# A change to a kernel

A Trainium2 kernel in raw Bass. Each change is traced through the code before it is run; then its result is given, and at the end why.

## The inputs

The reference program's inputs, by name, type and shape:

~~~text
x: float32 [2, 1024, 256]
ctx_1024: float32 [2, 77, 256]
mask_BxS2_if1: int32 [2, 77]
L0_attn_qW: float32 [4, 64, 64]
L0_attn_qb: float32 [4, 64]
L0_attn_kW: float32 [4, 64, 64]
L0_attn_kb: float32 [4, 64]
L0_attn_vW: float32 [4, 64, 64]
L0_attn_vb: float32 [4, 64]
L0_attn_oW: float32 [4, 64, 64]
L0_attn_ob: float32 [4, 64]
L0_attn_J: float32 [256]
L0_xattn_W0: float32 [256, 256]
L0_xattn_W1: float32 [256, 256]
L0_ffn_w1: float32 [8, 256, 1024]
L0_ffn_b1: float32 [8, 1024]
L0_ffn_w2: float32 [8, 1024, 256]
L0_ffn_b2: float32 [8, 256]
L1_attn_A_param: float32 [256]
L1_attn_B_vec: float32 [256]
L1_attn_C_vec: float32 [256]
L1_attn_D_vec: float32 [256]
L1_attn_W_proj: float32 [256, 256]
L1_attn_b_proj: float32 [256]
L1_attn_gamma: float32 [256]
L1_attn_beta: float32 [256]
L1_xattn_Wq: float32 [256, 256]
L1_xattn_bq: float32 [256]
L1_xattn_Wk: float32 [256, 256]
L1_xattn_bk: float32 [256]
L1_xattn_Wv: float32 [256, 256]
L1_xattn_bv: float32 [256]
L1_xattn_Wo: float32 [256, 256]
L1_xattn_bo: float32 [256]
L1_ffn_w_gate: float32 [768, 256]
L1_ffn_w_up: float32 [768, 256]
L1_ffn_w_down: float32 [256, 768]
~~~

## The kernel

This version passes the check below. Parts that the changes do not touch are left out, as marked.

~~~python
from contextlib import ExitStack
import concourse.bass as bass
import numpy as np
from concourse import mybir
F32 = mybir.dt.float32
F16 = mybir.dt.float16
BF16 = mybir.dt.bfloat16
I16 = mybir.dt.int16
U16 = mybir.dt.uint16
I32 = mybir.dt.int32
ACT = mybir.ActivationFunctionType
ALU = mybir.AluOpType
# ... lines 13 to 15 left out
B, L, D = 2, 1024, 256
T = B * L // P
TB = T // B
KD = D // P
H, DH = 16, 16
NP = H // 2
UN = B * NP
NQ = 4
DQ = D // NQ
# ... lines 25 to 35 left out
QK_UP = 64.0
# ... lines 37 to 39 left out
NEGATIVE = {(1, 0), (2, 0), (3, 0), (2, 1), (3, 2), (1, 3)}
# ... lines 41 to 52 left out
HT = 13
SPREAD = {2: (0, 0), 4: (1, 0), 6: (0, 1), 8: (1, 1), 11: (0, 2), 13: (1, 2)}
UX = T * KD
AHEAD = 3
OWN_SUMS = (2, 3, 4, 5, 6, 9, 13, 14)
NCR = NC5 + 1
DIVIDED_AT = (0, 1)
HP = HC // 2
W2 = 2 * DH
P_AT = (0, P, 2 * P, 3 * P, HC * LC - P)
OVER = HP * P - P_AT[HP]
REPEATED = max(at % LC for at in P_AT) + P
V_BANK = (7, 6)
V_AT = (0, KD * W2, KD * W2 + 2 * KD * W2, KD * W2 + 4 * KD * W2, KD * W2 + 6 * KD * W2)
V_PAIRS = ((0, 1), (0, 2), (1, 3), (2, 4), (3, 4))
def value_cut(k, c, pair):
    lo, hi = V_PAIRS[c]
    at = V_AT[c] + W2 * ((hi - lo) * k + pair - lo)
    return slice(at, at + W2)
VALUES_IN = {None: (6, slice(0, 512)), 0: (6, slice(0, 256)), 1: (2, slice(256, 512))}
XA_LN = {8: (LN_DN[5],), 11: (LN_DN[6],), 14: (LN_DN[7],), 17: (LN_E,), 23: (LN_E + 1,), 30: (LN_E + 2,)}
RSQRT_SEED = 0x5F3759DF
PROJ_BANK = ((6, 7), (6, 7), (5, 7), (6, 7))
Y_BANK = (4, 5, 4, 5, 4, 5, 4, 6)
MATRICES = (1, 2, 0)
WQ_AT = {UX - 2: (0, 1), UX - 1: (2,)}
# ... lines 79 to 85 stand in the diff
X_TOP_AT = 3
UI_PARTS = ((0, slice(0, 512)), (0, slice(512, 1024)), (0, slice(1024, T * P)), (1, slice(0, 1024)), (1, slice(1024, T * P))) \
    + tuple((c, slice(0, T * P)) for c in range(2, IC))
FINAL = ((0, 4), (4, 4), (8, 4), (12, 2), (14, 1), (15, 1))
FINAL_AT = (0, 0, 0, 0, 2, 3)
LAST_BANK = 4
def decoder(nc, a, out):
    w_kept = nc.dram_tensor("w_kept", (P, 18, D), F32, kind="Internal").ap()
    with ExitStack() as ctx:
        sems = {}
        def sem(name):
            if name not in sems:
                sems[name] = ctx.enter_context(nc.semaphore(name))
            return sems[name]
        WORDS = 53200
        arena = ctx.enter_context(nc.sbuf_tensor("arena", [P, WORDS], F32))
        PS = ctx.enter_context(nc.psum_tensor("banks", [P, 8, 512], F32))
        class Bump:
            def __init__(self, at, end):
                self.at, self.end = at, end
            def __call__(self, *shape, dt=F32):
                n = int(np.prod(shape))
                words = n if dt in (F32, I32) else (n + 1) // 2
                v = arena[:, self.at:self.at + words]
                self.at += words
# ... lines 111 to 123 left out
        qeps = keep(1)
# ... lines 125 to 134 left out
        ec = keep(1)
# ... lines 136 to 143 left out
        Wq4 = low(KD, 4, D)
        bq4 = low(4, D)
        wraw = low(4, NQ, DQ)
        braw = low(4, NQ, DQ)
# ... lines 148 to 164 left out
        Gm = l0x(B, LC)
        keepm = l0x(B * LC)
        maskb = l0x(B, LC, dt=BF16)
        ones_b = l0x(P, dt=BF16)
        l0x_late = Bump(10120, 13120)
        A0 = 13120
        SIZE = WORDS - A0
        def at(off, end=SIZE):
            return Bump(A0 + off, A0 + end)
        ring = at(0, 16384)
        W1r, W2r = [], []
        for _ in range(4):
            W1r.append(ring(KD, FF))
            W2r.append(ring(FT, D))
        att = at(8192)
        OSB = att(UN, 512)
        QKH = att(2, UN, TB, 2, 2 * DH, dt=F16)
        VV = att(UN, TB, 2 * DH)
        QS = [att(TB, 2, 4, DH, dt=F16) for _ in range(2)]
        KS = [att(TB, 2, 4, DH, dt=F16) for _ in range(2)]
        QT = [att(L, dt=F16) for _ in range(2)]
        KT = [att(L, dt=F16) for _ in range(2)]
        PT = [att(2, 2, 512) for _ in range(2)]
        PT.append(Bump(8072, 10120)(2, 2, 512))
        VS = [att(TB, 2, 32) for _ in range(2)]
# ... lines 190 to 195 stand in the diff
        qk_sb = {t: waiting[t - TB] if TB <= t < HT else ringed[t % 3] for t in range(T)}
        bias_sign = OSB[0:NQ, 0].rearrange("p (o n) -> p o n", o=NQ)
        bias_raw = OSB[0:NQ, 6, 0:D]
        sq = [prj(2 * D) for _ in range(2)]
        qn = [prj(2, NQ, DQ) for _ in range(2)]
        n2 = [prj(2, DQ) for _ in range(2)]
        nrm = [prj(2, DQ) for _ in range(2)]
        a5 = at(16384, 20480)
        ATT = [a5(2, D) for _ in range(2)]
        OT = [a5(2, KD, P) for _ in range(2)]
        rden = [a5(NP, 4) for _ in range(2)]
        a6 = at(16384, 16384 + 8 * 256)
        ATT0 = [a6(2, D) for _ in range(2)]
        OT0 = a6(2, KD, P)
        rden0 = a6(4, 4)
        mid = at(16384, 24576)
        hT = [mid(FT, TE * P) for _ in range(2)]
        b2b = mid(E, D)
        l1raw = [mid(KD, D) for _ in range(4)]
        XT = at(24576)(KD, T * P)
        zz = at(28672)
        ms = at(12288, 16384)
        memT = ms(T * P)
        memE = zz(T, LC)
        ctxR = zz(B, KD, REPEATED)
# ... lines 221 to 260 left out
        f1 = at(0)
        UF = f1(IC, T * P)
        GF = f1(IC, T * P)
        f2 = at(24576)
        ui = f2(IC, T * P, dt=I16)
        gi = f2(IC, T * P, dt=I16)
        si = [f2(T * P, dt=U16) for _ in range(2)]
        ones_row = l0x_late(P)
        top_parts = l0x_late(len(UI_PARTS))
        spent = Bump(5000, 5000 + 2 * KD * I1)(T * P)
        f4 = at(24576 + IC * T * P)
        g_signed = [f4(IC, P, dt=I16) for _ in range(4)]
        u_signed = [f4(IC, P, dt=I16) for _ in range(4)]
        xf = a["x"].rearrange("b s d -> (b s) d").rearrange("(t p) d -> p t d", p=P)
        of = out.rearrange("b s d -> (b s) d").rearrange("(t p) d -> p t d", p=P)
        def row(ap1d):
            return ap1d.rearrange("(a n) -> a n", a=1)
        def bank(n, dt=F32):
            v = PS[:, n, :]
            return v if dt == F32 else v.bitcast(dt)
        block = ctx.enter_context(nc.Block())
        sgn = lambda c, o: -1.0 if (c, o) in NEGATIVE else 1.0
        @block.sync
        def _(sp):
            for g in range(G4):
# ... lines 286 to 292 stand in the diff
            sp.dma_start(vraw[0:E * FT], a["L0_ffn_b1"].rearrange("e (k p) -> (e k) p", p=P)).then_inc(sem("vec_in"), 16)
            for i, w in enumerate(("attn_A_param", "attn_B_vec", "attn_C_vec", "attn_D_vec", "xattn_bq", "xattn_bk")):
                sp.dma_start(vraw[E * FT + KD * i:E * FT + KD * i + KD], a["L1_" + w].rearrange("(k p) -> k p", p=P)).then_inc(sem("vec_in"), 16)
            for i in range(2):
                sp.dma_start(Wmem[:, i], a[f"L0_xattn_W{i}"].rearrange("(k p) d -> p k d", p=P)).then_inc(sem("mem_in"), 16)
            sp.dma_start(keepm.bitcast(I32), a["mask_BxS2_if1"].rearrange("b l -> (b l)").rearrange("(a n) -> a n", a=1)
                         .to_broadcast([P, B * LC])).then_inc(sem("mem_in"), 16)
            def load_expert(e):
                sp.dma_start(W1r[e % 4], a["L0_ffn_w1"][e].rearrange("(k p) f -> p k f", p=P)).then_inc(sem(f"w1_in{e % 4}"), 16)
                sp.dma_start(W2r[e % 4], a["L0_ffn_w2"][e].rearrange("(k p) f -> p k f", p=P)).then_inc(sem(f"w2_in{e % 4}"), 16)
            sp.dma_start(wq[:, 0:6], a["L1_ffn_w_gate"].rearrange("(k p) d -> p k d", p=P)).then_inc(sem("w_gate_raw"), 16)
            sp.dma_start(wq[:, 6:12], a["L1_ffn_w_up"].rearrange("(k p) d -> p k d", p=P)).then_inc(sem("w_up_raw"), 16)
            sp.dma_start(wq[:, 12:18].rearrange("p (k c) d -> p k (c d)", k=KD),
                         a["L1_ffn_w_down"].rearrange("(k p) i -> p k i", p=P)).then_inc(sem("w_down_raw"), 16)
            def turned(u):
                sp.wait_ge(sem("qs"), u + 1)
                if u >= 1:
                    sp.wait_ge(sem("q_turned"), 16 * u)
                if u >= 2:
                    sp.wait_ge(sem("qk_done"), 2 * TB * (u - 1))
                sp.dma_start(QT[u % 2].rearrange("p (k n) -> p k n", k=TB), QS[u % 2].rearrange("p k h s d -> p k (h s d)"),
                             transpose=True).then_inc(sem("q_turned"), 16)
                sp.wait_ge(sem("ks"), u + 1)
                if u >= 1:
                    sp.wait_ge(sem("k_turned"), 16 * u)
# ... lines 318 to 360 left out
        def _(pool):
            pool.memset(ident, 0.0).then_inc(sem("const"), 1)
            pool.memset(ctxv.rearrange("p b d -> p (b d)"), 0.0).then_inc(sem("ctx_zeroed"), 1)
            pool.wait_ge(sem("const"), 1)
            pool.affine_select(out=ident, in_=ident, compare_op=ALU.not_equal, fill=1.0, base=0,
                               pattern=[[-1, P]], channel_multiplier=1).then_inc(sem("const"), 1)
            pool.wait_ge(sem("const"), 2)
            pool.tensor_copy(ident16, ident).then_inc(sem("const"), 1)
            pool.memset(ones, 1.0).then_inc(sem("const"), 1)
            pool.memset(qeps, QUAT_EPS / QK_UP ** 2).then_inc(sem("const"), 1)
            pool.memset(expo, -0.5).then_inc(sem("const"), 1)
            pool.memset(minus_magic, -MAGIC).then_inc(sem("magic"), 1)
            pool.memset(ones_b, 1.0).then_inc(sem("magic"), 1)
            pool.memset(Gm.rearrange("p b l -> p (b l)"), 0.0).then_inc(sem("const"), 1)
            for w in range(2):
                pool.memset(VS[w].rearrange("p t h w -> p (t h w)"), 0.0).then_inc(sem("const"), 1)
# ... lines 377 to 389 left out
            def low_part(t):
                pool.wait_ge(sem("qn"), t + 1)
                pool.wait_ge(sem("qk_hi"), t + 1)
                u0 = NP * (t // TB)
                src = qn[t % 2].rearrange("p m c d -> p m (c d)").rearrange("p m (u w) -> p m u w", u=NP)
                hi, lo = (QKH[:, :, u0:u0 + NP, t % TB, part, :] for part in range(2))
                pool.tensor_tensor(lo, src, hi, ALU.subtract).then_inc(sem("qk_lo"), 1)
            pool.wait_ge(sem("quat_b"), 1)
            for t in range(TB):
# ... lines 399 to 401 left out
                s4 = sq[t % 2].rearrange("p (m c d) -> p m c d", m=2, c=NQ)
# ... lines 403 to 411 left out
            def late_norm(t):
# ... lines 413 to 418 left out
                s4 = sq[t % 2].rearrange("p (m c d) -> p m c d", m=2, c=NQ)
# ... lines 420 to 422 left out
            def late_low(t):
                pool.wait_ge(sem("qn"), t + 1)
                u0 = NP * (t // TB)
                src = qn[t % 2].rearrange("p m c d -> p m (c d)").rearrange("p m (u w) -> p m u w", u=NP)
                hi, lo = (QKH[:, :, u0:u0 + NP, t % TB, part, :] for part in range(2))
# ... lines 428 to 440 left out
            for q in range(8):
                if q < 2:
                    pool.wait_ge(sem("att"), 2 * q + 2)
# ... lines 444 to 519 left out
                    x_plus_bproj(3)
                if n == 5:
                    x_plus_beta(3)
                for step in XA_LN.get(n, ()):
                    ln_power(step, 4)
                if n % 8 == 4 and n // 8 + 1 < G4:
                    x_plus_bo(n // 8 + 1)
            for half in range(2):
                ln_power(LN_E + 3 + half, 2, 2 * half)
            def largest(n, col):
                pool.wait_ge(sem("amax"), n + 1)
                pool.partition_all_reduce(sc[:, col + 10:col + 11], sc[:, col:col + 1], P, MAXABS).then_inc(sem("gmax"), 1)
            largest(0, 3)
            largest(1, 4)
            largest(2, 2)
            largest(3, 6)
            for i, (t, n) in enumerate(FINAL):
                ln_power(LN_F + i, n, FINAL_AT[i])
        @block.scalar
        def _(act):
            for m, b in enumerate(("qb", "kb", "vb", "ob")):
                act.dma_start(bias_raw[:, DQ * m:DQ * m + DQ], a["L0_attn_" + b]).then_inc(sem("quat_b_in"), 16)
            act.dma_start(Jb, row(a["L0_attn_J"]).to_broadcast([P, D])).then_inc(sem("j_in"), 16)
            def x_evac(t):
                act.wait_ge(sem("x_tr"), t + 1)
# ... lines 545 to 555 stand in the diff
                act.activation(VV[:, NP * (t // TB):NP * (t // TB) + NP, t % TB, :],
                               bank(3 + 2 * (t % 2))[:, 0:D].rearrange("p (u w) -> p u w", u=NP), ACT.Copy).then_inc(sem("v_evac"), 1)
            def square(t):
                act.wait_ge(sem("qk_biased"), t + 1)
                if t >= 2:
                    act.wait_ge(sem("n2"), t - 1)
                act.activation(sq[t % 2], qk_sb[t].rearrange("p m c d -> p (m c d)"), ACT.Square).then_inc(sem("sq"), 1)
            def norm(t):
                act.wait_ge(sem("n2"), t + 1)
                if t >= 2:
                    act.wait_ge(sem("qn"), t - 1)
                act.activation(nrm[t % 2].rearrange("p m d -> p (m d)"), n2[t % 2].rearrange("p m d -> p (m d)"), ACT.Sqrt,
                               scale=1.0 / QK_UP ** 2, bias=qeps).then_inc(sem("nrm"), 1)
            def high(t):
                act.wait_ge(sem("qn"), t + 1)
                u0 = NP * (t // TB)
                act.activation(QKH[:, :, u0:u0 + NP, t % TB, 0, :],
                               qn[t % 2].rearrange("p m c d -> p m (c d)").rearrange("p m (u w) -> p m u w", u=NP), ACT.Copy).then_inc(sem("qk_hi"), 1)
            for t in range(HT):
                if t + 1 < HT:
                    x_evac(t + 1)
                if t == TB:
                    norm(TB - 1)
                if 3 <= t < TB:
                    high(t - 3)
                if t < TB:
                    square(t)
                v_evac(t)
                if 1 <= t < TB:
# ... lines 585 to 591 stand in the diff
                    act.activation(ec, jred, ACT.Exp, scale=0.1 / D).then_inc(sem("j_exp"), 1)
            def exps(u, kt):
                for half in range(2):
                    n = 2 * (TB * u + kt) + half
                    act.wait_ge(sem("qk_done"), n + 1)
                    if half == 0 and TB * u + kt >= 3:
                        act.wait_ge(sem("pv_done"), TB * u + kt - 2)
                    act.activation(PT[(TB * u + kt) % 3][:, half], PS[:, 2 * (n % 3):2 * (n % 3) + 2, :], ACT.Exp,
                                   scale=DH ** -0.5 / QK_UP ** 2).then_inc(sem("exp_done"), 1)
            for u in range(UN):
                for kt in range(TB):
                    exps(u, kt)
            act.wait_ge(sem("mem_ctxT"), 1)
            act.wait_ge(sem("pv_done"), TB * UN)
            for b in range(B):
                rows = ctxT[:, :, LC * b:LC * b + LC]
                act.activation(ctxR[:, b, :, 0:LC], rows, ACT.Copy)
                act.activation(ctxR[:, b, :, LC:2 * LC], rows, ACT.Copy)
                act.activation(ctxR[:, b, :, 2 * LC:REPEATED], rows[:, :, 0:REPEATED - 2 * LC], ACT.Copy).then_inc(sem("ctx_rep"), 1)
            for q in range(4, 8):
                act.wait_ge(sem("at_tr"), q + 1)
                if q >= 6:
                    act.wait_ge(sem("wo_mm"), q - 1)
                act.activation(OT[q % 2].rearrange("p h k n -> p (h k n)"), bank(4 + q % 2), ACT.Copy).then_inc(sem("oT"), 1)
            def xT_evac(n, g, b0=0):
                act.wait_ge(sem("xg_tr"), n + 1)
                act.activation(XT[:, :, 512 * g:512 * g + 512], PS[:, b0:b0 + 2, :], ACT.Copy).then_inc(sem("xgT"), 1)
            def l1_weight(n):
                act.wait_ge(sem("l1_wtr"), n + 1)
                act.activation((WpT, WqT, WkT, WvT, WoT)[n].rearrange("p k d -> p (k d)"), bank(L1_BANK[n]), ACT.Copy).then_inc(sem("l1_wT"), 1)
            def mem_exp(hop, s):
                t0, t1 = MEM_SETS[s]
                act.wait_ge(sem("mem_d"), MEM_AT[hop, s] + 1)
                for t in range(t0, t1):
                    at = 2 * LC * (t - t0) + LC * hop
                    ins = act.activation(memE[:, t, :], bank(2 + s)[:, at:at + LC], ACT.Exp, scale=-1.0,
                                         bias=memS[:, 0, t:t + 1], accum_out=memS[:, 1, t:t + 1])
                ins.then_inc(sem("mem_e"), 1)
            def mem_evac(s):
                t0, t1 = MEM_SETS[s]
                act.wait_ge(sem("mem_wtr"), MEM_AT[0, s] + 1)
                act.activation(memT[0:LC, P * t0:P * t1], bank(0)[0:LC, 0:P * (t1 - t0)], ACT.Copy).then_inc(sem("mem_wT"), 1)
# ... lines 634 to 702 left out
            def numer(n):
# ... lines 704 to 706 left out
                for h in range(HC):
                    at = 8 * (n % 4) + h
                    own = {"accum_out": mxs[:, 32 + at:33 + at]} if n in OWN_SUMS else {}
                    ins = act.activation(Ex[n % 4][:, h, :], PS[:, 2 * (n % 2) + h // 4, LC * (h % 4):LC * (h % 4) + LC], ACT.Exp,
                                         scale=-1.0, bias=mxs[:, at:at + 1], **own)
                ins.then_inc(sem("xa_e"), 1)
            def p_evac(n):
# ... lines 714 to 719 left out
                act.activation(PTx[g % 2][:, NCR * k:NCR * k + NCR, P * j:P * j + P], turned, ACT.Copy).then_inc(sem("xa_pT"), 1)
            def wq_evac(n):
                act.wait_ge(sem("wq_tr"), n + 1)
                dst = (wgT, wuT, wdT)[MATRICES[n // 3]].rearrange("p a b -> p (a b)")
                act.activation(dst[:, 512 * (n % 3):512 * (n % 3) + 512], bank(n % 2), ACT.Copy).then_inc(sem("wqT"), 1)
# ... lines 725 to 750 left out
            def g2_magnitude(c):
                act.wait_ge(sem("f_k3"), 1)
                act.activation(gi[:, c, :], GF[:, c, :], ACT.Abs, scale=sc[:, 31:32])
            for n in range(2 * IC * G4):
                g, c = n // IC % G4, n % IC
                act.wait_ge(sem("gu_mm"), n + 1)
                act.activation((GF if n < IC * G4 else UF)[:, c, 512 * g:512 * g + 512], bank(2 + n % 4), ACT.Copy).then_inc(sem("gu"), 1)
                m = n - IC * G4
                c = m // 2
                if m >= 0 and m % 2 == 0 and c < IC:
                    act.wait_ge(sem("f_gi"), c + 1)
                    act.activation(GF[:, c, :], gi[:, c, :], ACT.Sigmoid, scale=sc[:, 25:26]).then_inc(sem("f_sig"), 1)
                if m >= 0 and m % 2 == 1 and c < IC and c not in SI_DVE:
# ... lines 764 to 766 left out
                    act.activation(si[c % 2], GF[:, c, :], ACT.Copy, scale=65536.0).then_inc(sem("f_si"), 1)
                if m == 2 * IC - 1:
                    act.wait_ge(sem("f_gi"), IC + 1)
                    act.activation(gate_top[:, IC * G4 + 1:IC * G4 + 2], gate_top16[:, 0:1], ACT.Sigmoid, scale=sc[:, 25:26]).then_inc(sem("f_sig"), 1)
# ... lines 771 to 774 left out
            act.wait_ge(sem("f_u_scale"), 1)
            for c, part in UI_PARTS:
                act.activation(ui[:, c, part], UF[:, c, part], ACT.Abs, scale=sc[:, 26:27]).then_inc(sem("f_ui"), 1)
            def f_signed(t):
                if t >= 4 and t % 4 == 3:
                    act.wait_ge(sem("f_round"), t // 4)
                elif t >= 4:
                    act.wait_ge(sem("f_oi"), t - 3 - t // 4 + 1)
                else:
                    act.wait_ge(sem("f_p"), IC)
                tile = slice(P * t, P * t + P)
                act.activation(g_signed[t % 4], GF[:, :, tile], ACT.Copy, scale=sc[:, 37:38])
                act.activation(u_signed[t % 4], UF[:, :, tile], ACT.Copy, scale=sc[:, 26:27]).then_inc(sem("f_signed"), 1)
            for t in range(3):
                f_signed(t)
            for t in range(T):
                if t % 4 != 3:
                    act.wait_ge(sem("f_o"), t + 1)
                    act.activation(UF[:, :, P * t:P * t + P], g_signed[t % 4], ACT.Copy).then_inc(sem("f_oi"), 1)
                if t + 3 < T:
                    f_signed(t + 3)
        @block.vector
        def _(dve):
            chain = [0]
            def link(ins):
# ... lines 800 to 811 stand in the diff
            dve.wait_ge(sem("quat_b"), 1)
            dve.wait_ge(sem("j_in"), 16)
            link(dve.tensor_scalar(Jk, Jb, float(1 / (2 * np.pi)), MAGIC, ALU.mult, ALU.add))
            link(dve.tensor_scalar(Jk, Jk, MAGIC, None, ALU.subtract))
            link(dve.scalar_tensor_tensor(Jb, Jk, -6.28125, Jb, ALU.mult, ALU.add))
            link(dve.scalar_tensor_tensor(Jb, Jk, -float(2 * np.pi - 6.28125), Jb, ALU.mult, ALU.add))
            dve.tensor_scalar(Jb, Jb, 3.1415925, -3.1415925, ALU.min, ALU.max).then_inc(sem("j_red"), 1)
            def mask():
                dve.wait_ge(sem("mem_in"), 16 * 5)
                link(dve.tensor_scalar(maskb.rearrange("p b l -> p (b l)"), keepm.bitcast(I32), 0.0, MASKED, ALU.is_equal, ALU.mult))
                dve.tensor_scalar(keepm, maskb.rearrange("p b l -> p (b l)"), 0.0, -1.0, ALU.is_equal, ALU.mult).then_inc(sem("mem_mask"), 1)
            def biased(t):
                dve.wait_ge(sem("qk_mm"), t + 1)
                if 3 <= t < TB:
                    dve.wait_ge(sem("sq"), t - 2)
                    dve.wait_ge(sem("qn"), t - 2)
                dve.tensor_tensor(qk_sb[t].rearrange("p m c d -> p (m c d)"), bank(2 + 2 * (t % 2)), bq4[:, 0:2].rearrange("p m d -> p (m d)"),
                                  ALU.add).then_inc(sem("qk_biased"), 1)
            def normed(t):
                dve.wait_ge(sem("nrm"), t + 1)
                if t >= 2:
                    dve.wait_ge(sem("qk_lo"), t - 1)
                link(dve.reciprocal(nrm[t % 2], nrm[t % 2]))
                dve.wait_ge(sem("qk_biased"), t + 1)
                dve.tensor_tensor(qn[t % 2], qk_sb[t], nrm[t % 2][:, :, None, :].to_broadcast([P, 2, NQ, DQ]), ALU.mult).then_inc(sem("qn"), 1)
            def low_part(t):
                dve.wait_ge(sem("qn"), t + 1)
                u0 = NP * (t // TB)
                src = qn[t % 2].rearrange("p m c d -> p m (c d)").rearrange("p m (u w) -> p m u w", u=NP)
                hi, lo = (QKH[:, :, u0:u0 + NP, t % TB, part, :] for part in range(2))
                link(dve.tensor_copy(hi, src))
                dve.tensor_tensor(lo, src, hi, ALU.subtract).then_inc(sem("qk_lo"), 1)
            def stage_queries(u):
                w = u % 2
                if u == NP:
# ... lines 847 to 861 left out
            def stage_values(u):
                w = u % 2
                if u == NP:
                    dve.wait_ge(sem("v_evac"), T)
                if u == 0:
                    dve.wait_ge(sem("j_exp"), 1)
                    dve.wait_ge(sem("const"), 9)
                    dve.wait_ge(sem("v_evac"), TB)
                    dve.tensor_scalar(bq4[:, 2], bq4[:, 2], ec, None, ALU.mult)
                    for v in range(2):
                        ins = dve.tensor_scalar(VS[v][:, :, :, DH:DH + 1], ones[:, 0:1, None, None].to_broadcast([P, TB, 2, 1]), ec, None, ALU.mult)
# ... lines 873 to 875 left out
                for h in range(2):
                    bias = bq4[:, 2, 2 * DH * (u % NP) + DH * h:2 * DH * (u % NP) + DH * h + DH]
                    ins = dve.scalar_tensor_tensor(VS[w][:, :, h, 0:DH], VV[:, u, :, DH * h:DH * h + DH], ec,
# ... lines 879 to 901 left out
            def late_qn(t):
                y, v = nrm[t % 2].rearrange("p m d -> p (m d)"), n2[t % 2].rearrange("p m d -> p (m d)")
                w = sq[t % 2][:, 0:2 * DQ]
# ... lines 905 to 912 left out
                link(dve.tensor_tensor(qn[t % 2], qk_sb[t], nrm[t % 2][:, :, None, :].to_broadcast([P, 2, NQ, DQ]), ALU.mult))
                u0 = NP * (t // TB)
                dve.tensor_copy(QKH[:, :, u0:u0 + NP, t % TB, 0, :],
                                qn[t % 2].rearrange("p m c d -> p m (c d)").rearrange("p m (u w) -> p m u w", u=NP)).then_inc(sem("qn"), 1)
            def late_v(t):
                dve.wait_ge(sem("v_mm"), t + 1)
                dve.tensor_copy(VV[:, NP * (t // TB):NP * (t // TB) + NP, t % TB, :],
                                bank(7)[:, 0:D].rearrange("p (u w) -> p u w", u=NP)).then_inc(sem("v_evac"), 1)
# ... lines 921 to 931 left out
                return ins
            def pair(q):
                t = TB * (q // 4) + q % 4
                return lambda j: X[:, t + 4 * j, :]
            def first_heads(q, part):
                dve.wait_ge(sem("o_tr"), 2 * q + part + 1)
                if part == 0 and q >= 2:
                    dve.wait_ge(sem("at_tr"), q - 1)
                o = bank(7).rearrange("p (u j w) -> p u j w", u=4, j=4)
                link(dve.reciprocal(rden0, o[:, :, :, DH]))
                for half in range(2):
                    ins = dve.tensor_tensor(ATT0[q % 2][:, half, P * part:P * part + P].rearrange("p (u h d) -> p u h d", u=4, h=2),
                                            o[:, :, half::2, 0:DH], rden0[:, :, half::2, None].to_broadcast([P, 4, 2, DH]), ALU.mult)
                link(ins)
                dve.sem_inc(sem("att"), 1)
            def first_turned(q):
                dve.wait_ge(sem("at_tr"), q + 1)
                dve.tensor_copy(OT0.rearrange("p h k n -> p (h k n)"), bank(7)).then_inc(sem("oT"), 1)
            def out_residual(r, b):
                t = TB * (r // 4) + r % 4
                dve.wait_ge(sem("wo_mm"), r + 1)
                dve.wait_ge(sem("x_plus_bo"), G4 if r >= 4 else 2)
                xv = X[:, t:t + 5:4, :]
                link(dve.tensor_tensor(xv, bank(b).rearrange("p (h d) -> p h d", h=2), xv, ALU.add))
                stats((pair(r), 2), 2 * (r % 2)).then_inc(sem("ln_stat"), 1)
# ... lines 957 to 967 stand in the diff
                if late < T and u % 2 == 0:
                    late_x(late)
                if late < T and u % 2 == 1:
                    late_biased(late)
                if u < HT - TB:
                    late_qn(TB + u)
                if u in (HT - TB, HT - TB + 1):
                    late_qn(HT if u == HT - TB else T - 1)
                if late < T and u % 2 == 1:
                    late_v(late)
                if u >= NP:
                    q = (u - NP) // 2
                    if u % 2 == 0:
                        if q >= 1:
                            out_norm(q - 1)
                        first_heads(q, 0)
                        first_heads(q, 1)
                    else:
                        first_turned(q)
                        out_residual(q, 7)
                dve.wait_ge(sem("pv_done"), TB * u + TB)
                dve.tensor_copy(OSB[:, u], bank(6)).then_inc(sem("o_evac"), 1)
                if u == HT - TB:
                    late_qn(T - 2)
            for t in range(HT):
                biased(t)
                if t == 4:
                    mask()
                    dve.wait_ge(sem("mem_ctx_tr"), 1)
                    dve.tensor_copy(ctxT, bank(6)[:, 0:KD * B * LC].rearrange("p (k l) -> p k l", k=KD)).then_inc(sem("mem_ctxT"), 1)
                    dve.wait_ge(sem("vec_tr"), 1)
                    dve.tensor_copy(vecT, bank(7)[:, 0:E * FT + 6 * KD]).then_inc(sem("vec_T"), 1)
                if t == 6:
                    dve.wait_ge(sem("mem_mask"), 1)
                    for k in range(KD):
                        dve.wait_ge(sem("mem_cw_mm"), k + 1)
                        dve.tensor_tensor(CWT[:, k], bank(6 + k)[:, 0:2 * B * LC].rearrange("p (i l) -> p i l", i=2),
                                          keepm[:, None, :].to_broadcast([P, 2, B * LC]), ALU.mult).then_inc(sem("mem_cw"), 1)
                if t == 8:
                    dve.wait_ge(sem("mem_g_mm"), 1)
                    dve.tensor_copy(Gm[0:LC], bank(6)[0:LC, 0:B * LC].rearrange("p (b l) -> p b l", b=B)).then_inc(sem("mem_g"), 1)
                if 2 <= t <= TB:
                    normed(t - 2)
                if t == TB:
                    normed(TB - 1)
                if t == TB + 1:
                    low_part(TB - 1)
# ... lines 1015 to 1021 stand in the diff
            for q in range(4, 8 + 3):
                if q < 8:
                    dve.wait_ge(sem("o_tr"), q + 5)
                    if q >= 6:
                        dve.wait_ge(sem("at_tr"), q - 1)
                    o = PS[:, 2 * (q % 2):2 * (q % 2) + 2, :].rearrange("p a b -> p (a b)").rearrange("p (u j w) -> p u j w", u=NP, j=4)
                    link(dve.reciprocal(rden[q % 2], o[:, :, :, DH]))
                    for half in range(2):
                        ins = dve.tensor_tensor(ATT[q % 2][:, half].rearrange("p (u h d) -> p u h d", u=NP, h=2),
                                                o[:, :, half::2, 0:DH], rden[q % 2][:, :, half::2, None].to_broadcast([P, NP, 2, DH]), ALU.mult)
                    ins.then_inc(sem("att"), 1)
                if q == 5:
                    out_norm(3)
                if 6 <= q < 8 + 2:
                    out_residual(q - 2, 6 + q % 2)
                if q >= 7:
                    out_norm(q - 3)
            def mem_lowest(hop, s):
                t0, t1 = MEM_SETS[s]
                dve.wait_ge(sem("mem_h" if hop else "mem_s"), s + 1)
                dve.tensor_reduce(memS[:, 0, t0:t1],
                                  bank(2 + s)[:, 0:2 * LC * (t1 - t0)].rearrange("p (j i l) -> p j i l", i=2, l=LC)[:, :, hop, :],
                                  AX.X, ALU.min).then_inc(sem("mem_d"), 1)
            def mem_weights(hop, s):
                t0, t1 = MEM_SETS[s]
# ... lines 1047 to 1305 left out
            def scale(src, dst, factor):
# ... lines 1307 to 1317 left out
            scale(10, 20, 1.0)
# ... lines 1319 to 1337 left out
            scale(13, 25, sc[:, 20:21])
# ... lines 1339 to 1361 left out
            scale(14, 30, sc[:, 28:29])
# ... lines 1363 to 1373 left out
            scale(12, 24, sc[:, 20:21])
# ... lines 1375 to 1382 left out
            scale(16, 33, sc[:, 36:37])
# ... lines 1384 to 1388 left out
                    dve.wait_ge(sem("f_o"), t + 1)
                    dve.tensor_copy(UF[:, :, P * t:P * t + P], g_signed[t % 4]).then_inc(sem("f_round"), 1)
            for t in range(8):
                f_round(t)
            def final_sum(i):
                t, n = FINAL[i]
                xv = X[:, t:t + n, :].rearrange("p t d -> p (t d)")
                y = bank(LAST_BANK)[:, 0:D] if t == T - 1 else PS[:, t % 8 // 2:(t % 8 + n + 1) // 2, :].rearrange("p a b -> p (a b)")[:, 0:n * D]
                dve.wait_ge(sem("down_mm"), i + 1)
                dve.scalar_tensor_tensor(xv, y, sc[:, 33:34], xv, ALU.mult, ALU.add).then_inc(sem("down_y"), 1)
                dve.wait_ge(sem("down_y"), i + 1)
                stats((lambda j: X[:, t + j, :], n), FINAL_AT[i]).then_inc(sem("ln_stat"), 1)
            def final_norm(i):
                t, n = FINAL[i]
                view = lambda j: X[:, t + j, :]
                dve.wait_ge(sem("ln_rstd"), LN_F + i + 1)
                normalise(view, view, n, FINAL_AT[i]).then_inc(sem("ln_f"), 1)
            for i in range(len(FINAL)):
                t = FINAL[i][0]
                final_sum(i)
                for q in range(t + 8, min(t + 12, T)) if t % 4 == 0 else ():
                    f_round(q)
                if t < T - 2:
                    final_norm(i)
            final_norm(len(FINAL) - 2)
# ... lines 1414 to 1420 stand in the diff
                    pe.wait_ge(sem("xT"), t - 1)
                for k in range(KD):
                    mm = pe.transpose(bank(t % 2)[:, P * k:P * k + P], X[:, t, P * k:P * k + P], ident)
                mm.then_inc(sem("x_tr"), 1)
            def project(t):
                pe.wait_ge(sem("xT"), t + 1)
                if t >= 2:
                    pe.wait_ge(sem("qk_biased"), t - 1)
                    pe.wait_ge(sem("v_evac"), t - 1)
                pb = 2 + 2 * (t % 2)
                for k in range(KD):
                    mm = pe.matmul(bank(pb), xTs[t % 2][:, k], Wq4[:, k, 0:2, :].rearrange("p m d -> p (m d)"), start=(k == 0), stop=(k == KD - 1))
                mm.then_inc(sem("qk_mm"), 1)
                for k in range(KD):
                    mm = pe.matmul(bank(pb + 1)[:, 0:D], xTs[t % 2][:, k], Wq4[:, k, 2, :], start=(k == 0), stop=(k == KD - 1))
                mm.then_inc(sem("v_mm"), 1)
            def scores(n):
                u, kt, half = n // (2 * TB), n // 2 % TB, n % 2
                if n % (2 * TB) == 0:
                    pe.wait_ge(sem("q_turned"), 16 * u + 16)
                    pe.wait_ge(sem("k_turned"), 16 * u + 16)
                if n >= 3:
                    pe.wait_ge(sem("exp_done"), n - 2)
                for h in range(2):
                    mm = pe.matmul(bank(2 * (n % 3) + h), KT[u % 2][64 * h:64 * h + 64, P * kt:P * kt + P],
# ... lines 1446 to 1465 left out
            def late_project(t, k, m):
                x = xTs[t % 2]
                if m == 0 and k == 0:
                    pe.wait_ge(sem("xT"), t + 1)
                if m == 2 and k == 0:
                    pe.wait_ge(sem("qk_biased"), t + 1)
                c = D * (m % 2)
                mm = pe.matmul(bank(7)[:, c:c + D], x[:, k], Wq4[:, k, m, :], start=(k == 0), stop=(k == KD - 1))
                if k == KD - 1 and m >= 1:
                    mm.then_inc(sem(("qk_mm", "v_mm")[m - 1]), 1)
            def first_turn(q, part):
                if part:
                    pe.wait_ge(sem("att"), 2 * q + 1)
                elif q:
                    pe.wait_ge(sem("ln_stat"), LN_A + q)
                else:
                    pe.wait_ge(sem("v_evac"), T)
                    pe.wait_ge(sem("o_evac"), NP)
                for n in range(4):
                    mm = pe.transpose(bank(7)[:, P * n:P * n + P], OSB[:, 4 * part + n, P * q:P * q + P], ident)
                mm.then_inc(sem("o_tr"), 1)
            def first_att_turn(q):
                pe.wait_ge(sem("att"), 2 * q + 2)
                for n in range(4):
                    mm = pe.transpose(bank(7)[:, P * n:P * n + P], ATT0[q % 2][:, n // 2, P * (n % 2):P * (n % 2) + P], ident)
# ... lines 1491 to 1496 stand in the diff
                    mm.then_inc(sem("wo_mm"), 1)
            def first_out(q, step):
                if step in (0, 5):
                    first_turn(q, step // 5)
                if step == 9:
                    first_att_turn(q)
                if 11 <= step < 15:
                    first_proj(q, (step - 11) // 2, (step - 11) % 2)
            def attn_unit(u):
                for kt in range(TB):
                    for n in range(2 * (TB * u + kt) + 3, 2 * (TB * u + kt) + 5):
                        if n < 2 * TB * UN:
                            scores(n)
                    late, step = HT + u // 2, TB * (u % 2) + kt
                    if late < T and step == 0:
                        late_turn(late)
                    values(u, kt)
                    if late < T and step in SPREAD:
                        late_project(late, *SPREAD[step])
                    if u >= NP:
                        first_out((u - NP) // 2, TB * (u % 2) + kt)
            def running(n):
# ... lines 1519 to 1525 stand in the diff
                for o in range(NQ):
                    mm = pe.matmul(bank(6 + half).rearrange("p (m c d) -> p m c d", m=2, c=NQ)[:, :, o, :], bias_sign[:, o, :],
                                   bias_raw[:, 2 * DQ * half:2 * DQ * half + 2 * DQ].rearrange("p (m d) -> p m d", m=2), start=True, stop=True)
            mm.then_inc(sem("quat_b_all"), 1)
# ... lines 1530 to 1536 stand in the diff
                    pe.wait_ge(sem("mem_in"), 16 * 5)
                    for k in range(KD):
                        for b in range(B):
                            mm = pe.transpose(bank(6)[:, B * LC * k + LC * b:B * LC * k + LC * b + LC], ctxv[0:LC, b, P * k:P * k + P], ident[0:LC, 0:LC])
                    mm.then_inc(sem("mem_ctx_tr"), 1)
                    pe.wait_ge(sem("vec_in"), 16 * 7)
                    nv = E * FT + 6 * KD
                    pe.transpose(bank(7)[:, 0:nv], vraw[0:nv, :], ident[0:nv, 0:nv]).then_inc(sem("vec_tr"), 1)
                if t == 5:
                    pe.wait_ge(sem("mem_ctxT"), 1)
                    pe.wait_ge(sem("vec_T"), 1)
                    for k in range(KD):
                        for hop in range(2):
                            for m in range(KD):
                                mm = pe.matmul(bank(6 + k)[:, B * LC * hop:B * LC * hop + B * LC], Wmem[:, hop, m, P * k:P * k + P], ctxT[:, m, :],
                                               start=(m == 0), stop=(m == KD - 1))
                        mm.then_inc(sem("mem_cw_mm"), 1)
                if t == 7:
                    pe.wait_ge(sem("mem_cw"), KD)
                    for b in range(B):
                        for k in range(KD):
                            mm = pe.matmul(bank(6)[0:LC, LC * b:LC * b + LC], ctxT[:, k, LC * b:LC * b + LC], CWT[:, k, 1, LC * b:LC * b + LC],
                                           start=(k == 0), stop=(k == KD - 1))
                    mm.then_inc(sem("mem_g_mm"), 1)
            pe.wait_ge(sem("qk_biased"), HT)
            pe.wait_ge(sem("v_evac"), HT)
# ... lines 1563 to 1566 left out
            def out_turn(q):
# ... lines 1568 to 1570 left out
                if q >= 6:
                    pe.wait_ge(sem("att"), q + 3)
                for n in range(NP):
                    mm = pe.transpose(PS[:, 2 * (q % 2) + n // 4, P * (n % 4):P * (n % 4) + P], OSB[:, NP * b + n, P * i:P * i + P], ident)
                mm.then_inc(sem("o_tr"), 1)
            def att_turn(q):
                pe.wait_ge(sem("att"), q + 5)
# ... lines 1578 to 1582 left out
            def out_proj(q):
# ... lines 1584 to 1588 left out
                for half in range(2):
                    for k in range(KD):
                        mm = pe.matmul(bank(6 + q % 2)[:, D * half:D * half + D], OT[q % 2][:, half, k], Wq4[:, k, 3, :], start=(k == 0), stop=(k == KD - 1))
# ... lines 1592 to 1982 left out
~~~

## The check

Each version is built for the chip and then run in the instruction-level simulator with its race detector on. The run must end, and the outputs must be finite and agree with the reference within bounds. A version can fail by a data race, a semaphore race, a deadlock, NaN or inf, wrong values, a read of memory that it has not written, or a refusal by the build. The simulator fills memory that was never written with NaN and refuses most reads of bytes that still belong to an earlier tile. The race detector takes semaphore waits and drains, with what follows from them, as order. Queue order serves between TensorE's matmuls and transposes, except in the row-tile case below; on another engine it does not order a compute instruction's write after an earlier compute instruction's read, whatever the distance. It also counts as data races, when nothing orders them, two engines on one PSUM bank and 32-partition quadrant, reads included; two matmuls from different row tiles of one tiling mode into one bank and quadrant; and two Pool instructions in which different Q7 cores both read or both write the same 16 partitions, the cores being counted from each operand's start partition. A wait on an engine's compute instruction covers its earlier compute instructions. Most reads of SBUF or PSUM bytes last written under another tensor's name are refused, padding included.

## Change 1, to the kernel above

~~~diff
--- before.py
+++ after.py
@@ -79,7 +79,7 @@
 WQ_LAST = ((4, 5), (6, 7), (8,), ())
 SI_DVE = (0, 2, 4)
 WARMING = 10
-STARTING = 6
+STARTING = 14
 UPPER_ACT = ((1, 0), (1, 1), (1, 2), (1, 3), (3, 0), (3, 1))
 UPPER_DVE = ((3, 2), (3, 3))
 G2_AT = 17
@@ -190,6 +190,7 @@
         xTs = [att(KD, P) for _ in range(2)]
         Jb = att(D)
         Jk = att(D)
+        wo_raw = att(NQ, DQ)
         prj = at(8192 + (UN - 8) * 512, 8192 + UN * 512)
         ringed = [prj(2, NQ, DQ) for _ in range(3)]
         waiting = [OSB[:, 1 + i].rearrange("p (m c d) -> p m c d", m=2, c=NQ) for i in range(HT - TB)]
@@ -286,7 +287,7 @@
                 sp.dma_start(X[:, 4 * g:4 * g + 4, :], xf[:, 4 * g:4 * g + 4, :]).then_inc(sem(f"x_in{g}"), 16)
                 if g == 0:
                     for m, w in enumerate(("qW", "kW", "vW", "oW")):
-                        sp.dma_start(wraw[0:64, m], a["L0_attn_" + w].rearrange("w d o -> d w o")).then_inc(sem("quat_w_in"), 16)
+                        sp.dma_start(wo_raw[0:64] if m == 3 else wraw[0:64, m], a["L0_attn_" + w].rearrange("w d o -> d w o")).then_inc(sem("out_w_in" if m == 3 else "quat_w_in"), 16)
             sp.wait_ge(sem("ctx_zeroed"), 1)
             for b in range(B):
                 sp.dma_start(ctxv[0:LC, b, :], a["ctx_1024"][b]).then_inc(sem("mem_in"), 16)
@@ -545,11 +546,13 @@
                 if t >= 2:
                     act.wait_ge(sem("v_mm"), t - 1)
                 act.activation(xTs[t % 2], bank(t % 2)[:, 0:KD * P].rearrange("p (k n) -> p k n", k=KD), ACT.Copy).then_inc(sem("xT"), 1)
+            act.wait_ge(sem("const"), 5)
+            act.activation(ec, qeps, ACT.Sqrt)
             act.wait_ge(sem("const"), 9)
             x_evac(0)
-            act.wait_ge(sem("quat_w_in"), 16 * 4)
+            act.wait_ge(sem("quat_w_in"), 16 * 3)
             for c, o in UPPER_ACT:
-                ins = act.activation(Wq4[64:128, c // 2, :, DQ * o:DQ * o + DQ], wraw[0:64, :, c ^ o, :], ACT.Copy, scale=sgn(c, o))
+                ins = act.activation(Wq4[64:128, c // 2, 0:3, DQ * o:DQ * o + DQ], wraw[0:64, 0:3, c ^ o, :], ACT.Copy, scale=sgn(c, o))
             ins.then_inc(sem("quat_w_upper"), 1)
             def v_evac(t):
                 act.wait_ge(sem("v_mm"), t + 1)
@@ -585,7 +588,7 @@
                     norm(t - 1)
                 if t in (TB - 1, TB):
                     high(t - 2)
-                if t == TB + 1:
+                if t == HT - 2:
                     act.wait_ge(sem("j_red"), 1)
                     act.activation(Jk, Jb, ACT.Sin, accum_out=jred).then_inc(sem("j_sin"), 1)
                     act.wait_ge(sem("j_sin"), 1)
@@ -800,12 +803,12 @@
                 chain[0] += 1
                 ins.then_inc(sem("dve_chain"), 1)
                 dve.wait_ge(sem("dve_chain"), chain[0])
-            dve.wait_ge(sem("quat_w_in"), 16 * 4)
+            dve.wait_ge(sem("quat_w_in"), 16 * 3)
             for c in (0, 2):
                 for o in range(NQ):
-                    dve.tensor_scalar(Wq4[0:64, c // 2, :, DQ * o:DQ * o + DQ], wraw[0:64, :, c ^ o, :], sgn(c, o), None, ALU.mult)
+                    dve.tensor_scalar(Wq4[0:64, c // 2, 0:3, DQ * o:DQ * o + DQ], wraw[0:64, 0:3, c ^ o, :], sgn(c, o), None, ALU.mult)
             for c, o in UPPER_DVE:
-                ins = dve.tensor_scalar(Wq4[64:128, c // 2, :, DQ * o:DQ * o + DQ], wraw[0:64, :, c ^ o, :], sgn(c, o), None, ALU.mult)
+                ins = dve.tensor_scalar(Wq4[64:128, c // 2, 0:3, DQ * o:DQ * o + DQ], wraw[0:64, 0:3, c ^ o, :], sgn(c, o), None, ALU.mult)
             ins.then_inc(sem("quat_w"), 1)
             dve.wait_ge(sem("quat_b_all"), 1)
             dve.tensor_copy(bq4.rearrange("p m d -> p (m d)"), PS[:, 6:8, :].rearrange("p a b -> p (a b)")).then_inc(sem("quat_b"), 1)
@@ -957,11 +960,19 @@
             def out_norm(r):
                 dve.wait_ge(sem("ln_rstd"), LN_A + r + 1)
                 normalise(pair(r), pair(r), 2, 2 * (r % 2)).then_inc(sem("ln_a"), 1)
+            def output_weights():
+                dve.wait_ge(sem("out_w_in"), 16)
+                for c in range(NQ):
+                    for o in range(NQ):
+                        ins = dve.tensor_scalar(Wq4[64 * (c % 2):64 * (c % 2) + 64, c // 2, 3, DQ * o:DQ * o + DQ], wo_raw[0:64, c ^ o, :], sgn(c, o), None, ALU.mult)
+                ins.then_inc(sem("quat_w"), 1)
             def attn_unit(u):
                 if u + 1 < UN:
                     stage_queries(u + 1)
                     stage_keys(u + 1)
                     stage_values(u + 1)
+                if u == NP - 2:
+                    output_weights()
                 if 1 <= u <= 9:
                     quantised((u - 1) // 3, (u - 1) % 3)
                 late = HT + u // 2
@@ -1015,7 +1026,7 @@
                     stage_queries(0)
                 if t == TB + 2:
                     stage_keys(0)
-                if t == TB + 3:
+                if t == HT - 1:
                     stage_values(0)
             for u in range(UN):
                 attn_unit(u)
@@ -1414,7 +1425,7 @@
             final_norm(len(FINAL) - 1)
         @block.tensor
         def _(pe):
-            pe.wait_ge(sem("const"), 9)
+            pe.wait_ge(sem("const"), 2)
             def x_turn(t):
                 pe.wait_ge(sem(f"x_in{t // 4}"), 16)
                 if t >= 2:
@@ -1491,6 +1502,7 @@
                 mm.then_inc(sem("at_tr"), 1)
             def first_proj(q, half, k):
                 if half == 0 and k == 0:
+                    pe.wait_ge(sem("quat_w"), 2)
                     pe.wait_ge(sem("oT"), q + 1)
                 mm = pe.matmul(bank(7)[:, D * half:D * half + D], OT0[:, half, k], Wq4[:, k, 3, :], start=(k == 0), stop=(k == KD - 1))
                 if half == 1 and k == KD - 1:
@@ -1519,7 +1531,9 @@
                 for _ in range(n):
                     pe.matmul(bank(5)[:, 0:P], ident, ident, start=True, stop=True)
             running(STARTING)
+            pe.wait_ge(sem("const"), 9)
             x_turn(0)
+            x_turn(1)
             pe.wait_ge(sem("quat_sign"), 5)
             pe.wait_ge(sem("quat_b_in"), 16 * 4)
             for half in range(2):
@@ -1530,7 +1544,7 @@
             pe.wait_ge(sem("quat_w"), 1)
             pe.wait_ge(sem("quat_w_upper"), 1)
             for t in range(HT):
-                if t + 1 < HT:
+                if 2 <= t + 1 < HT:
                     x_turn(t + 1)
                 project(t)
                 if t == 3:
~~~

### Trace

1. The hunks in order:
- `STARTING` 6 → 14: more warm-up matmuls into bank 5.
- `wo_raw = att(NQ, DQ)`: 256 new words in the arena.
- SP: the `oW` load goes to `wo_raw` on `out_w_in`; three loads stay on `quat_w_in`.
- ScalarE: wait `const` 5 and a Sqrt of `qeps` into `ec`; `quat_w_in` 48; upper weights limited to `0:3`.
- ScalarE: the J block moves from t 9 to t 11.
- VectorE: `quat_w_in` 48, weights limited to `0:3`; new `output_weights()` at u 6; `stage_values(0)` moves from t 11 to t 12.
- TensorE: first wait `const` 2, `const` 9 after the warm-up, `x_turn(1)` hoisted, `quat_w` 2 in `first_proj`, loop guard `2 <= t + 1`.

2. Warm-up. Does `const` 2 cover `ident`? Pool increments are ident memset 1, `affine_select` 2, `ident16` copy 3, `ones` 4, `qeps` 5, `expo` 6, `Gm` 7, `VS` 8 and 9. That total matches the existing wait for 9. The second increment is the completion of `affine_select`, which itself waited for the memset. The warm-up matmuls read only `ident`, and Pool's later `tensor_copy(ident16, ident)` is a read too. Bank 5 is next touched by `project(1)` on TensorE (2+2·1+1 = 5), then by `v_evac(1)` after `v_mm` 2. Fourteen writes instead of six change no order there.

3. Space for `wo_raw`, in words. `att` starts at 8192. OSB takes 8192 → 16384; QKH 16384 halves → 24576; VV 4096 → 28672; QS and KS 2048 → 30720; QT and KT 2048 → 32768; two PT 4096 → 36864; VS 1024 → 37888; xTs 512 → 38400; Jb and Jk 512 → 38912; `wo_raw` 256 → 39168. SIZE is 53200 − 13120 = 40080, so 912 words (3648 bytes) remain. The third PT sits at 8072 absolute, outside.

4. Can another live buffer own 38912..39168? Among the printed buffers are the low area and the ring, which ends at 16384; `mid` ends at 24576. Regions built on `at(24576)` and `at(28672)` belong to later phases; `ctxR` is written by ScalarE only after `pv_done` reaches TB*UN. Placements in the omitted layout lines cannot be checked. The printed lines show no live alias.

5. The load. `wo_raw[0:64]` is [64, 4, 64] and the source `d w o` is [64, 4, 64]. The conditional semaphore gives `quat_w_in` 3·16 = 48 and `out_w_in` 16. Both printed waits on `quat_w_in` ask 48, the full sum, so no partial count is trusted. The Trainium skill (DMA: Bandwidth & Descriptors) says that only the full increment means landed data; both semaphores are waited at their full count.

6. Weight slices. `Wq4[64:128, c // 2, 0:3, 64o:64o+64]` is [64, 3, 64], as is `wraw[0:64, 0:3, c ^ o, :]`. `wraw[:, 3]` is no longer written; does anything still read it? All three printed builders stop at 3, so no unwritten byte is read. `project` and `late_project` use m 0 to 2 only.

7. `output_weights` runs c 0..3 and o 0..3, 16 writes. For c = 1, o = 0: output partitions 64..127, k 0, columns 0:64, from `wo_raw[0:64, 1]`, sign −1 because (1, 0) is in NEGATIVE. For c = 3, o = 3: k 1, columns 192:256, from index 0, sign +1. This is the same formula as before for m = 3. One SBUF tensor input and an output at partition 64 match the form in `UPPER_DVE`. The last instruction raises `quat_w` to 2, and a wait on it covers the fifteen before.

8. Readers of m = 3. `first_proj` waits `quat_w` 2 at half 0, k 0 and first runs at u 8, step 11. `out_proj` comes after it in TensorE's program. Could the wait hang? VectorE raises it at u 6, needing only the early load, and nothing at u 6 needs TensorE's u 8. Both increments of `quat_w` come from VectorE in order, so waits 1 and 2 are unambiguous.

9. The Sqrt warm-up on ScalarE. `qeps` is Pool's fifth `const` increment, so the read is ordered and the value is positive. It writes `ec`, which the later Exp writes again. Is that write-after-write ordered? Before the Exp, ScalarE executes `act.wait_ge(sem("j_sin"), 1)`, incremented by its own Sin, a later instruction than the Sqrt; that wait covers the Sqrt. VectorE reads `ec` only after `j_exp`. The operands are [P, 1] as in the Exp.

10. The J block at t = 11 against `stage_values(0)` at t = 12. ScalarE at 11 does `x_evac(12)`, `v_evac(11)`, then J. `x_evac(12)` needs `x_tr` 13, issued by TensorE at t 11 before `project(11)`; `project(11)` needs `qk_biased` 10 and `v_evac` 10. VectorE has passed `biased(12)` only if `qk_mm` 13 arrived, which needs `v_evac` 11, already given at ScalarE's t 10. VectorE then blocks on `j_exp`; ScalarE reaches it through `v_evac(11)`, which needs only `project(11)`. Its squares and norms ended at t 8, so there is no cycle. `project(12)` needs `qk_biased` 11, given earlier. `bq4[:, 2]` is scaled after `biased(12)` and in a different slice from `0:2`.

11. Hoisted `x_turn(1)`. It waits `x_in0` 16, writes bank 1, and gives `x_tr` 2. The loop then does 2 at t 1, 3 at t 2, up to 12 at t 11; t 12 does none. The order of `x_tr` is unchanged, and 13 turns are issued. `x_evac(0)` reads bank 0 while bank 1 is written, so there is no bank overlap. `x_turn(2)` waits `xT` 1 before rewriting bank 0. The bias matmuls follow into 6 and 7 as before.

12. Weighing. The riskiest new accesses are the m = 3 weight reads, closed by `pe.wait_ge(sem("quat_w"), 2)`, and the extra write of `ec`, closed by the `j_sin` wait. The remaining doubt is an unseen alias at arena offset 38912 or an unseen wait on the fourth `quat_w_in` load. On the printed lines the version is expected to pass.

Verdict before the run: it passes the check (chance of passing: 88 in 100).

### Result

The version passed the check.

## Why change 1 passed

A near version failed with a semaphore race:

~~~text
SemaphoreRace: DVE (I-2445) waits for semaphore $101 quat_w_in >= 48, which can be met by SP (I-53) (incremented it to 16), SP (I-54) (incremented it to 32), SP (I-55) (incremented it to 48) and also by SP (I-54) (incremented it to 32), SP (I-55) (incremented it to 48), SP (I-56) (incremented it to 64): on hardware the wait may pass after either.
~~~

From that version to this one:

~~~diff
--- before.py
+++ after.py
@@ -191,4 +191,5 @@
         Jb = att(D)
         Jk = att(D)
+        wo_raw = att(NQ, DQ)
         prj = at(8192 + (UN - 8) * 512, 8192 + UN * 512)
         ringed = [prj(2, NQ, DQ) for _ in range(3)]
@@ -287,5 +288,5 @@
                 if g == 0:
                     for m, w in enumerate(("qW", "kW", "vW", "oW")):
-                        sp.dma_start(wraw[0:64, m], a["L0_attn_" + w].rearrange("w d o -> d w o")).then_inc(sem("quat_w_in"), 16)
+                        sp.dma_start(wo_raw[0:64] if m == 3 else wraw[0:64, m], a["L0_attn_" + w].rearrange("w d o -> d w o")).then_inc(sem("out_w_in" if m == 3 else "quat_w_in"), 16)
             sp.wait_ge(sem("ctx_zeroed"), 1)
             for b in range(B):
@@ -961,8 +962,8 @@
                 normalise(pair(r), pair(r), 2, 2 * (r % 2)).then_inc(sem("ln_a"), 1)
             def output_weights():
-                dve.wait_ge(sem("quat_w_in"), 16 * 4)
+                dve.wait_ge(sem("out_w_in"), 16)
                 for c in range(NQ):
                     for o in range(NQ):
-                        ins = dve.tensor_scalar(Wq4[64 * (c % 2):64 * (c % 2) + 64, c // 2, 3, DQ * o:DQ * o + DQ], wraw[0:64, 3, c ^ o, :], sgn(c, o), None, ALU.mult)
+                        ins = dve.tensor_scalar(Wq4[64 * (c % 2):64 * (c % 2) + 64, c // 2, 3, DQ * o:DQ * o + DQ], wo_raw[0:64, c ^ o, :], sgn(c, o), None, ALU.mult)
                 ins.then_inc(sem("quat_w"), 1)
             def attn_unit(u):
~~~

The easiest place to break is the `quat_w_in` count. The change lowers both printed waits on it, VectorE's and ScalarE's, to `16 * 3`, so the first builders no longer wait for the `oW` load. In the near version `oW` still raised `quat_w_in`. Its message says DVE (I-2445), waiting for 48, can be met by SP I-53, I-54 and I-55, and also by I-54, I-55 and I-56. The count then does not prove that the first load, likely `qW`, has landed. The issue order of the four loads does not help: the Trainium skill (DMA: Bandwidth & Descriptors) says completion is not FIFO per issuing engine, and that another transfer's increments can fill a shared count.

The passing version raises `sem("out_w_in" if m == 3 else "quat_w_in")`. Only three increments of 16 remain on `quat_w_in`, so 48 is its full total, and `output_weights` waits for 16, the full total of `out_w_in`. The race rule comes from the message, and the skill page supports it. The separate `wo_raw` buffer changes where the bytes land; the separate semaphore is what removes the ambiguity. `wo_raw` without the new semaphore is not run.

The late builder's output is guarded by `pe.wait_ge(sem("quat_w"), 2)` in `first_proj`. The simulator pass shows nothing about a chip run.

The trace in hindsight. Step 5 decided it: three loads give 48, the fourth has its own 16, and each wait asks for its semaphore's full sum. Step 12 ranks other accesses as riskier, but the near version's run points to step 5's place.

Step 8 is false where it says `first_proj` "first runs at u 8, step 11". The step is `TB * (u % 2) + kt` with `TB` = 8, so u 8 reaches only 0 to 7, and step 11 is u 9, kt 3. Its comparison with "TensorE's u 8" should name u 9; the absence of a cycle stands.

Steps 4 and 12 left open an unseen alias of `wo_raw` and an unseen wait on the fourth `quat_w_in` load. The pass closes both for the simulator only.

To carry over. When a wait on a semaphore shared by several DMAs is lowered to cover fewer of them, check that the increments the wait is meant to count total exactly the awaited count, and that each excluded DMA signals another semaphore or has its increment ordered after the wait or after those counted increments.
